# Decoder layer: self-attention, linear cross-attention and top-1 routed expert feed-forward

A Trainium2 kernel in raw Bass, and a series of changes to it. Each change is traced through the code, then its result is given.

The first phase runs token groups of 256 through a software pipeline of self-attention, cross-attention, normalisation and routing. `rounds` unrolls the first six and the last few rounds and runs the middle in a `Fori` loop of two groups each. GpSimd then scatters each group's rows from `pay` to per-expert regions of `expert_rows` by indirect DMA. In the second phase SP fetches blocks of 128 rows, TensorE, ScalarE and VectorE run the expert's two matmuls and relu, and GpSimd scatters the result to `out`. Every order between engines comes from counting semaphores: `Steps` turns a group or block number and a step name into the count to wait for, a plain integer in unrolled code and a register value inside loops.

## The inputs

The reference program's inputs, by name, type and shape:

~~~text
x: float32 [128, 64, 128]
ctx_1024: float32 [128, 64, 128]
mask_Bx1xSxS2_bf0: bool [128, 1, 64, 64]
L0_attn_qkv_w: float32 [384, 128]
L0_attn_qkv_b: float32 [384]
L0_attn_out_w: float32 [128, 128]
L0_attn_out_b: float32 [128]
L0_xattn_wq_w: float32 [128, 128]
L0_xattn_wq_b: float32 [128]
L0_xattn_wk_w: float32 [128, 128]
L0_xattn_wk_b: float32 [128]
L0_xattn_wv_w: float32 [128, 128]
L0_xattn_wv_b: float32 [128]
L0_xattn_wo_w: float32 [128, 128]
L0_xattn_wo_b: float32 [128]
L0_xattn_ln_g: float32 [128]
L0_xattn_ln_b: float32 [128]
L0_ffn_centroids: float32 [8, 128]
L0_ffn_ln_g: float32 [8, 128]
L0_ffn_ln_b: float32 [8, 128]
L0_ffn_w1: float32 [8, 512, 128]
L0_ffn_b1: float32 [8, 512]
L0_ffn_w2: float32 [8, 128, 512]
L0_ffn_b2: float32 [8, 128]
~~~

## The kernel

This version passes the check below. Parts that the changes do not touch are left out, as marked.

~~~python
from contextlib import ExitStack
import numpy as np
import concourse.bass as bass
from concourse import mybir
FP32 = mybir.dt.float32
F32R = mybir.dt.float32r
BF16 = mybir.dt.bfloat16
I32 = mybir.dt.int32
U32 = mybir.dt.uint32
ALU = mybir.AluOpType
ACT = mybir.ActivationFunctionType
AX = mybir.AxisListType
P = 128
D = 128
H, HD = 16, 8
SQ = 64
J = 2
TG = J * P
E, F = 8, 512
FC = F // P
EPS = 1e-5
NEG = -1.0e30
ROW = 136
C_A, C_B, C_R, C_C, C_AL, C_ID = range(D, D + 6)
class Steps:
    def __init__(self, sem, names, total):
        self.sem, self.names, self.next, self.total = sem, names.split(), 0, total
    def at(self, n, name):
        if isinstance(n, int):
            n = min(n, self.total - 1)
        return n * len(self.names) + (self.names.index(name) + 1)
    def done(self, name):
        assert self.names[self.next] == name, (self.names[self.next], name)
        self.next = (self.next + 1) % len(self.names)
        return self.sem, 1
class Group:
    def __init__(self, c, it=None):
        self.c, self.it = c, it
        self.n = c if it is None else it * 2 + c
        self.half = c // 2 if it is None else it + c // 2
        self.par = c % 2
    def back(self, k):
        return Group(self.c - k, self.it)
    def within(self, total):
        return self.it is not None or 0 <= self.c < total
class Block:
    def __init__(self, c, it=None, step=0):
        self.c, self.it, self.step = c, it, step
        self.n = c if it is None else it * step + c
        self.half = c // 2 if it is None else it * (step // 2) + c // 2
        self.quarter = c // 4 if it is None or step < 4 else it * (step // 4) + c // 4
    def on(self, k):
        return Block(self.c + k, self.it, self.step)
class Waits:
    passed = None
def wait_for(eng, sem, v, alone=False):
    if not isinstance(v, int):
        eng.wait_ge(sem, v)
        if alone or eng.engine in (mybir.EngineType.Pool, mybir.EngineType.SP):
            eng.sem_inc(Waits.passed, 1)
    elif v > 0:
        eng.wait_ge(sem, v)
def wait(eng, steps, n, name, alone=False):
    wait_for(eng, steps.sem, steps.at(n, name), alone)
def wait_freed(eng, g, *steps):
    for st, n, name in steps if g.it is None else steps[:1]:
        wait(eng, st, n, name)
def wait_dma(eng, sems, g, count=1):
    wait_for(eng, sems[g.par], (g.half + 1) * (16 * count))
def decoder_kernel(nc, x, ctx, mask, wself, wcross, bcol, brow, cent, w1t, lngb, b1c, w2t, b2r,
                   consts, negq, negk, padc, out):
    NB = x.shape[0]
    T = NB * SQ
    NT = T // P
    NG = NT // J
    CAP = T + P
    NBLK = NT + E
    x_rows = x.rearrange("b s d -> (b s) d")
    c_rows = ctx.rearrange("b s d -> (b s) d")
    o_rows = out.rearrange("b s d -> (b s) d")
    m_rows = mask.rearrange("b o s k -> (b o s) k").rearrange("(t p) k -> p t k", p=P)
    rows = nc.dram_tensor("expert_rows", [E * CAP + P, ROW], FP32, kind="Internal").ap()
    es = ExitStack()
    with es:
        def sb(name, shape, dt=FP32):
            return es.enter_context(nc.sbuf_tensor(name, shape, dt))
        def two(name, shape, dt=FP32):
            return [sb(f"{name}_{i}", shape, dt) for i in range(2)]
        def sem(name):
            return es.enter_context(nc.semaphore(name))
        ws = sb("ws", [P, 6, D])
        WQ, WQR, WK, WKR, WV, WO = (ws[:, i, :] for i in range(6))
# ... lines 93 to 119 left out
        tri_b = sb("tri_b", [P, P], BF16)
        ones_b = sb("ones_b", [P, P], BF16)
        half = sb("half", [P, J])
        bvx = sb("bvx", [P, P])
        w1 = sb("w1", [P, E, F])
        w2 = sb("w2", [P, E, FC, D])
        gb = sb("gb", [P, 2, E])
        b1 = sb("b1", [P, E, FC])
        b2 = sb("b2", [P, E, D])
        mk = sb("mk", [P, NT, SQ // 4], I32)
        pen = sb("pen", [P, NT])
        tokid = sb("tokid", [P, J])
        xin = two("xin", [P, J, D])
        xn = two("xn", [P, J, D])
        xT = sb("xT", [P, TG])
        t1 = two("t1_", [P, TG])
        t2 = two("t2_", [P, TG])
        qf = sb("qf", [P, TG])
        kf = sb("kf", [P, TG])
# ... lines 139 to 209 left out
        bank = [es.enter_context(nc.psum_tensor(f"bank{i}", [P, 512], FP32)) for i in range(8)]
        M = bank[0:3]
        B1 = bank[3:5]
        B2 = bank[5:7]
        BO_ = bank[7]
# ... lines 215 to 247 left out
        s_pe = sem("setup_tensor")
        s_tab = sem("block_table")
        s_zero = sem("setup_vector_zeros")
        s_pz = sem("setup_pool_zeros")
        s_mask = sem("setup_mask")
        s_chain = sem("block_table_chain")
        d_rb = [sem(f"dma_rows{i}") for i in range(4)]
        d_o = [sem(f"dma_out{i}") for i in range(2)]
        ffn = {k: Steps(sem(f"ffn_{k}"), k, NBLK) for k in
               ("pe_xT", "pe_h", "pe_hT", "pe_y", "act_xT", "act_relu", "dve_xh", "dve_h",
                "dve_yb", "dve_yo", "pool_base", "pool_id")}
        Waits.passed = sem("waits_passed")
        def wait_b(eng, kind, n):
            wait(eng, ffn[kind], n, kind)
        def wait_rows(eng, b):
            wait_for(eng, d_rb[b.c % 4], (b.quarter + 1) * 16)
        def wait_out(eng, b):
            wait_for(eng, d_o[b.c % 2], b.half * 16)
        block = es.enter_context(nc.Block())
        FIRST, TOTAL = 6, NG + 4
        LOOPS = (NG - 1 - FIRST) // 2
        def rounds(eng, one):
            for i in range(FIRST):
                one(Group(i))
            with eng.Fori(0, LOOPS) as it:
                one(Group(FIRST, it))
                one(Group(FIRST + 1, it))
            for i in range(FIRST + 2 * LOOPS, TOTAL):
                one(Group(i))
        N_CONST = 13
        @block.sync
        def _(sp):
# ... lines 280 to 292 left out
            def load(g):
                wait(sp, dv_l, g.n - 2, "n1")
                sp.dma_start(xin[g.par][:, :, :],
                             x_rows[bass.ds(g.n * TG, TG), :].rearrange("(j p) d -> p j d", j=J)
                             ).then_inc(d_x[g.par], 16)
            def one(g):
# ... lines 299 to 303 left out
                if t.within(NG):
                    wait(sp, dv_t, t.n - 2, "x1")
                    sp.dma_start(xr[t.par][:, :, :],
                                 x_rows[bass.ds(t.n * TG, TG), :].rearrange("(j p) d -> p j d", j=J)
# ... lines 308 to 330 left out
            for e in range(E):
                at = nc.sync.value_load(pri[0:1, e:e + 1], min_val=0, max_val=(e + 1) * CAP - P)
                sp.dma_start(rows[bass.ds(at, P), :], padt[:, :]).then_inc(d_pad, 16)
            sp.wait_ge(d_pad, 16 * (E + 1))
            sp.wait_ge(d_s[0], 16 * J * ((NG + 1) // 2))
            sp.wait_ge(d_s[1], 16 * J * (NG // 2))
            def fetch(b):
                wait_b(sp, "pool_id", b.n - 4)
                wait_b(sp, "dve_yo", b.n - 4)
                at = nc.sync.value_load(bti[0:1, 1, bass.ds(b.n, 1)], min_val=0, max_val=E * CAP)
                sp.dma_start(rb[b.c % 4][:, :], rows[bass.ds(at, P), :]).then_inc(d_rb[b.c % 4], 16)
            for c in range(4):
                fetch(Block(c))
# ... lines 344 to 346 left out
            for i in range(2):
                sp.wait_ge(d_o[i], 16 * NBLK // 2)
        @block.tensor
        def _(pe):
            mm, tr = nc.tensor.matmul, nc.tensor.transpose
            pe.wait_ge(d_const, 16 * N_CONST)
            pe.wait_ge(s_vec, 2)
            mm(M[0][:, 0:D], bvx[:, :], WO, start=True, stop=True).then_inc(s_pe, 1)
            pe.wait_ge(d_weights, 32)
            for e in range(E):
# ... lines 357 to 361 left out
            def one(g):
                f, s, a, t, r = g, g.back(1), g.back(2), g.back(3), g.back(4)
                F_, S_, A_, T_, R_ = (q.within(NG) for q in (f, s, a, t, r))
# ... lines 365 to 378 left out
                def pv(k):
                    j, c = k // 2, k % 2
                    wait(pe, ac_a, a.n, f"e{k}")
                    if k == 0:
                        wait(pe, dv_a, a.n - 1, "ot")
                    for i in range(8):
                        h = 8 * c + i
                        o_ = BO_[32 * (h // 4):32 * (h // 4) + 32,
                                 j * 256 + (h % 4) * SQ:j * 256 + (h % 4 + 1) * SQ]
                        last = mm(o_, vau[a.par][:, j, h, :], prob[k % 2][:, i * SQ:(i + 1) * SQ],
                                  start=True, stop=True, tile_position=(0, 32 * (h // 4)))
                    last.then_inc(*pe_a.done(f"p{k}"))
# ... lines 391 to 423 left out
                if T_:
                    wait_dma(pe, d_c, t)
                    wait_freed(pe, g, (dv_t, t.n - 1, "y1"), (ac_f, f.n - 1, "V1"))
                    for j in range(J):
                        last = tr(M[2][:, j * P:(j + 1) * P], cin[t.par][:, j, :], identf)
# ... lines 429 to 431 left out
                if F_:
                    wait(pe, ac_f, f.n, "xT")
                    wait_freed(pe, g, (dv_t, t.n, "x1"), (dv_f, f.n - 1, "q2"))
                    mm(M[0][:, 0:TG], WQ, xT[:, :], start=True, stop=True)
                    mm(M[0][:, TG:2 * TG], WQR, xT[:, :], start=True, stop=True
# ... lines 437 to 439 left out
                if T_:
                    wait(pe, dv_t, t.n, "n1")
                    wait_freed(pe, g, (ac_f, f.n, "xT"), (ac_s, s.n - 1, "m1"), (dv_r, r.n - 1, "tot"))
                    for j in range(J):
# ... lines 444 to 455 left out
                if T_:
                    wait(pe, ac_t, t.n, "cT")
                    wait_freed(pe, g, (dv_f, f.n, "q2"), (dv_t, t.n, "x1"))
                    for j in range(J):
                        last = mm(M[0][:, j * 256:(j + 1) * 256], cxT[:, j * P:(j + 1) * P],
# ... lines 461 to 470 left out
                if R_:
                    wait(pe, dv_r, r.n, "p1")
                    wait_freed(pe, g, (dv_f, f.n, "k2"), (ac_t, t.n, "cT"), (dv_t, t.n - 1, "y1"))
                    for j in range(J):
                        last = tr(M[2][:, j * P:(j + 1) * P], xp[:, j, :], identf)
# ... lines 476 to 480 left out
                if T_:
                    wait(pe, dv_t, t.n, "v")
                    for j in range(J):
                        last = mm(M[0][:, j * 256:(j + 1) * 256], v2[:, j, :], k2[:, j, :, :],
                                  start=True, stop=True)
                    last.then_inc(*pe_t.done("gram"))
                if R_:
                    wait(pe, ac_r, r.n, "xT")
                    wait_freed(pe, g, (ac_t, t.n, "Q2"), (ac_f, f.n, "xT"), (ac_s, s.n - 1, "m1"))
                    for j in range(J):
# ... lines 491 to 495 left out
                if F_:
                    wait_freed(pe, g, (ac_r, r.n, "xT"), (dv_f, f.n, "k2"))
                    for j in range(J):
                        last = mm(M[2][:, j * D:(j + 1) * D], xT[:, j * P:(j + 1) * P], WV,
                                  start=True, stop=True)
                    last.then_inc(*pe_f.done("V"))
                if T_:
                    wait(pe, dv_t, t.n, "mt")
                    for j in range(J):
                        for b in range(2):
# ... lines 506 to 515 left out
                if T_:
                    wait(pe, ac_t, t.n, "R")
                    wait(pe, ac_t, t.n, "Q2")
                    wait_freed(pe, g, (ac_f, f.n, "V1"), (ac_r, r.n, "xT"))
                    for j in range(J):
                        last = mm(M[2][:, j * 256:(j + 1) * 256], q2[:, j * P:(j + 1) * P],
# ... lines 522 to 539 left out
            def expert(b):
                return nc.tensor.value_load(bti[0:1, 0, bass.ds(b.n, 1)], min_val=0, max_val=E - 1)
            def transposed(b):
                wait_b(pe, "dve_xh", b.n)
                wait_b(pe, "act_xT", b.n - 2)
                tr(fx[b.c % 2][:, 0:P], xh[b.c % 2][:, :], identf).then_inc(*ffn["pe_xT"].done("pe_xT"))
            def hidden(b, e):
                u = b.c % 2
                wait_b(pe, "act_xT", b.n)
                wait_b(pe, "dve_h", b.n - 2)
                mm(B1[u][:, :], xhT[u][:, :], w1[:, bass.ds(e, 1), :], start=True, stop=True
                   ).then_inc(*ffn["pe_h"].done("pe_h"))
            def turned(b):
                u = b.c % 2
                wait_b(pe, "dve_h", b.n)
                wait_b(pe, "act_relu", b.n - 2)
                for c in range(FC):
                    last = tr(B2[u][:, c * P:(c + 1) * P], hs[u][:, c * P:(c + 1) * P], identf)
                last.then_inc(*ffn["pe_hT"].done("pe_hT"))
            def second(b, e):
                u = b.c % 2
                wait_b(pe, "act_relu", b.n)
                wait_b(pe, "dve_yb", b.n - 2)
                for c in range(FC):
                    last = mm(fy[u][:, 0:D], hT[u][:, c, :], w2[:, bass.ds(e, 1), c, :],
                              start=c == 0, stop=c == FC - 1)
                last.then_inc(*ffn["pe_y"].done("pe_y"))
            pe.wait_ge(s_tab, 1)
            pe.wait_ge(s_pool, 2)
            transposed(Block(0))
            hidden(Block(0), expert(Block(0)))
            def step(b):
                transposed(b.on(1))
                turned(b)
                hidden(b.on(1), expert(b.on(1)))
                second(b, expert(b))
# ... lines 576 to 584 left out
        def _(ac):
            act, cp = nc.scalar.activation, nc.scalar.copy
            def one(g):
                f, s, a, t, r = g, g.back(1), g.back(2), g.back(3), g.back(4)
                F_, S_, A_, T_, R_ = (q.within(NG) for q in (f, s, a, t, r))
                def exp(k):
                    wait(ac, pe_a, a.n, f"s{k}")
                    if k < 2:
                        wait(ac, pe_a, a.n - 1, f"p{k + 2}")
                    else:
                        wait(ac, pe_a, a.n, f"p{k - 2}")
                    act(prob[k % 2][:, :], B2[k % 2][:, :], ACT.Exp).then_inc(*ac_a.done(f"e{k}"))
                if F_:
                    wait(ac, pe_f, f.n, "xT")
# ... lines 599 to 631 left out
                if R_:
                    wait(ac, pe_r, r.n, "xT")
                    wait(ac, pe_r, r.n - 1, "aff")
                    cp(xpT[:, :], M[2][:, 0:TG]).then_inc(*ac_r.done("xT"))
                if F_:
                    wait(ac, pe_f, f.n, "V")
# ... lines 638 to 642 left out
                if R_:
                    wait(ac, dv_r, r.n, "g1")
                    wait(ac, dv_r, r.n - 1, "al1")
                    act(ea[:, :], mx8[:, :, 0], ACT.Exp, scale=-1.0).then_inc(*ac_r.done("ea"))
                if T_:
                    wait(ac, pe_t, t.n, "R")
# ... lines 649 to 662 left out
            def turned(b):
                u = b.c % 2
                wait_b(ac, "pe_xT", b.n)
                wait_b(ac, "pe_h", b.n - 2)
                cp(xhT[u][:, :], M[u][:, 0:P]).then_inc(*ffn["act_xT"].done("act_xT"))
            def relu(b):
                u = b.c % 2
                e = nc.scalar.value_load(bti[0:1, 0, bass.ds(b.n, 1)], min_val=0, max_val=E - 1)
                wait_b(ac, "pe_hT", b.n)
                wait_b(ac, "pe_y", b.n - 2)
                for c in range(FC):
                    last = act(hT[u][:, c, :], B2[u][:, c * P:(c + 1) * P], ACT.Relu,
                               bias=b1[:, bass.ds(e, 1), c])
                last.then_inc(*ffn["act_relu"].done("act_relu"))
            turned(Block(0))
            turned(Block(1))
            relu(Block(0))
            turned(Block(2))
            relu(Block(1))
            with nc.scalar.Fori(1, NBLK // 2 - 1) as it:
                turned(Block(1, it, 2))
                relu(Block(0, it, 2))
                turned(Block(2, it, 2))
                relu(Block(1, it, 2))
            turned(Block(NBLK - 1))
            relu(Block(NBLK - 2))
            relu(Block(NBLK - 1))
        @block.vector
        def _(dv):
            v = nc.vector
            def bias_norm(eng_steps, n, src, key, b, a):
                for j in range(J):
                    v.bn_stats(stat[key][:, j, :], src(j)).then_inc(*eng_steps.done(f"{b}{j}"))
                wait(dv, eng_steps, n, f"{b}1", alone=True)
                for j in range(J):
                    v.bn_aggr(mv[key][:, j, :], stat[key][:, j, :]).then_inc(*eng_steps.done(f"{a}{j}"))
            def normalise(eng_steps, dst, src, key, nm):
                for j in range(J):
                    v.tensor_scalar(dst(j), src(j), mv[key][:, j, 0:1], rs[key][:, j:j + 1],
                                    ALU.subtract, ALU.mult).then_inc(*eng_steps.done(f"{nm}{j}"))
            def norm_x(g):
                if not g.within(NG):
                    return
                wait_dma(dv, d_x, g)
                wait(dv, po_l, g.n - 1, "eps")
                wait(dv, dv_l, g.n - 1, "n1")
                bias_norm(dv_l, g.n, lambda j: xin[g.par][:, j, :], "L", "b", "a")
                wait(dv, po_l, g.n, "pow")
                wait(dv, pe_f, g.n - 2, "xT")
                normalise(dv_l, lambda j: xn[g.par][:, j, :], lambda j: xin[g.par][:, j, :], "L", "n")
            def one(g):
                f, s, a, t, r = g, g.back(1), g.back(2), g.back(3), g.back(4)
                F_, S_, A_, T_, R_ = (q.within(NG) for q in (f, s, a, t, r))
                def row_max(k):
                    j, c = k // 2, k % 2
                    wait(dv, pe_s, s.n, f"s{k}")
                    wait(dv, dv_s, s.n - 1, "lo")
                    v.tensor_reduce(mx[:, j, 8 * c:8 * c + 8],
                                    B1[c][:, :].rearrange("p (h k) -> p h k", k=SQ), AX.X, ALU.max
                                    ).then_inc(*dv_s.done(f"m{k}"))
                if T_:
                    wait(dv, pe_t, t.n, "out")
                    wait(dv, po_t, t.n, "xb")
                    wait(dv, po_t, t.n - 1, "x1b")
                    wait(dv, dv_t, t.n - 1, "x2")
                    v.tensor_tensor(x1[:, :, :].rearrange("p j d -> p (j d)"), M[0][:, 0:TG],
                                    xr[t.par][:, :, :].rearrange("p j d -> p (j d)"), ALU.add
                                    ).then_inc(*dv_t.done("x1"))
                    wait(dv, dv_t, t.n, "x1")
                    bias_norm(dv_t, t.n, lambda j: x1[:, j, :], "T", "b", "a")
                if R_:
                    px = pay[r.par]
                    wait(dv, dv_t, r.n, "x2")
                    bias_norm(dv_r, r.n, lambda j: px[:, j, 0:D], "R", "b", "a")
                if T_:
                    wait(dv, po_t, t.n, "pow")
                    wait(dv, po_t, t.n - 1, "xnb")
                    wait(dv, dv_t, t.n - 1, "y1")
                    normalise(dv_t, lambda j: xn1[:, j, :], lambda j: x1[:, j, :], "T", "n")
                if R_:
# ... lines 743 to 795 left out
                if T_:
# ... lines 797 to 799 left out
                    for b in range(2):
                        rows_ = slice(64 * b, 64 * b + 64)
                        v.tensor_tensor(k2[rows_, :, b, :], kv[rows_, :, 0, :],
                                        BK2[rows_].unsqueeze(1).broadcast_to((64, J, D)), ALU.add
                                        ).then_inc(*dv_t.done(f"k{b}"))
                    v.tensor_tensor(v2[:, :, :], kv[:, :, 1, :], BV2.unsqueeze(1).broadcast_to((P, J, D)),
                                    ALU.add).then_inc(*dv_t.done("v"))
                if F_:
                    wait(dv, po_f, f.n, "kf")
# ... lines 809 to 836 left out
                if T_:
                    wait(dv, pe_t, t.n, "gram")
                    wait(dv, pe_t, t.n - 1, "R")
                    v.tensor_tensor(mt2[:, :, :, :].rearrange("p j b d -> p (j b) d"),
                                    M[0][:, :].rearrange("p (a d) -> p a d", d=D),
                                    headmask.unsqueeze(1).broadcast_to((P, 2 * J, D)), ALU.mult
                                    ).then_inc(*dv_t.done("mt"))
                if R_:
                    wait(dv, pe_r, r.n, "aff")
                    v.tensor_copy(aff[:, :, :].rearrange("p j e -> p (j e)"), M[1][:, 0:J * E]
                                  ).then_inc(*dv_r.done("aff"))
                    wait(dv, dv_r, r.n, "aff")
                    wait(dv, ac_r, r.n - 1, "ea", alone=True)
                    for j in range(J):
                        v.max(mx8[:, j, :], aff[:, j, :]).then_inc(*dv_r.done(f"g{j}"))
                    wait(dv, dv_r, r.n, "g1", alone=True)
                    for j in range(J):
                        v.max_index(ix8[:, j, :], mx8[:, j, :], aff[:, j, :]).then_inc(*dv_r.done(f"i{j}"))
                    wait(dv, dv_r, r.n, "i1")
                    v.tensor_copy(idf[:, :], ix8[:, :, 0]).then_inc(*dv_r.done("idf"))
                    wait(dv, dv_r, r.n, "idf")
                    v.tensor_scalar(idf[:, :], idf[:, :], float(E - 1), None, ALU.min
                                    ).then_inc(*dv_r.done("idm"))
                    wait(dv, dv_r, r.n, "idm")
                    for j in range(J):
# ... lines 862 to 865 left out
                if R_:
                    wait(dv, ac_r, r.n, "ea")
                    v.tensor_scalar(ea1[:, :], ea[:, :], 1.0, None, ALU.add).then_inc(*dv_r.done("al1"))
                    wait(dv, dv_r, r.n, "al1")
                    v.reciprocal(px[:, :, C_AL], ea1[:, :]).then_inc(*dv_r.done("al"))
# ... lines 871 to 880 left out
                if R_:
# ... lines 882 to 890 left out
                    wait(dv, dv_r, r.n, "pr")
                    v.tensor_reduce(slf[:, :], rk[:, :, :], AX.X, ALU.add).then_inc(*dv_r.done("sl"))
                    wait(dv, dv_r, r.n, "sl")
                    v.scalar_tensor_tensor(slf[:, :], idf[:, :], float(CAP), slf[:, :], ALU.mult, ALU.add
# ... lines 895 to 904 left out
                if T_:
                    wait(dv, pe_t, t.n, "o2")
                    wait(dv, po_t, t.n, "xnb")
                    wait(dv, dv_t, t.n - 1, "z1")
                    o2v = M[2][:, :].rearrange("p (j b d) -> p j b d", j=J, b=2)
                    for b in range(2):
                        rows_ = slice(64 * b, 64 * b + 64)
                        v.tensor_tensor(y1[rows_, :, :], o2v[rows_, :, b, :], xn1[rows_, :, :], ALU.add
                                        ).then_inc(*dv_t.done(f"y{b}"))
                    wait(dv, dv_t, t.n, "y1")
                    bias_norm(dv_t, t.n, lambda j: y1[:, j, :], "U", "c", "d")
                norm_x(g.back(-1))
# ... lines 917 to 924 left out
                        v.tensor_scalar(qex[:, :, i, :], qst[s.par][:, :, :].bitcast(FP32),
                                        own4s[:, i:i + 1], None, ALU.mult).then_inc(*dv_s.done(f"e{i}"))
                if T_:
                    wait(dv, po_t, t.n, "zg")
                    wait_dma(dv, d_s, t.back(2), J)
                    v.tensor_tensor(pay[t.par][:, :, 0:D], yn[:, :, :], x1[:, :, :], ALU.add
                                    ).then_inc(*dv_t.done("x2"))
            for i in range(2):
                v.memset(qst[i][:, :, :].bitcast(FP32), 0.0)
                v.memset(qz[i][:, :, :, :].bitcast(FP32), 0.0)
                v.memset(vau[i][:, :, :, :], 0.0)
                v.memset(pay[i][:, :, :], 0.0)
            v.memset(khi[:, :, :].bitcast(FP32), 0.0)
            v.memset(klo[:, :, :].bitcast(FP32), 0.0)
            v.memset(cnt[:, :, :], 0.0)
            v.memset(ones_b[:, :], 1.0).then_inc(s_zero, 1)
            dv.wait_ge(s_zero, 1)
            dv.wait_ge(d_const, 16 * N_CONST)
            for i in range(2):
                for b in range(2):
                    v.memset(vau[i][64 * b:64 * b + 64, :, :, 16 * b + HD:16 * b + HD + 1], 1.0)
            v.tensor_copy(tokid[:, :], tok0)
            v.tensor_copy(negq_b[:, :], nqf[:, :])
            v.tensor_copy(negk_b[:, :], nkf[:, :])
            v.tensor_copy(ident_b[:, :], identf)
            v.tensor_copy(tri_b[:, :], trif).then_inc(s_vec, 1)
            v.tensor_copy(bvx[:, :], bc[:, 5:6].broadcast_to((P, P))).then_inc(s_vec, 1)
            dv.wait_ge(s_pe, 1)
            v.tensor_tensor(BO, M[0][:, 0:D], BO, ALU.add).then_inc(s_vec, 1)
            dv.wait_ge(s_vec, 3)
            v.tensor_reduce(pen[:, :], mk[:, :, :], AX.X, ALU.max).then_inc(s_mask, 1)
            dv.wait_ge(s_mask, 1)
            v.tensor_scalar(pen[:, :], pen[:, :], -3.0e38, 1.0e38, ALU.mult, ALU.mult).then_inc(s_mask, 1)
            dv.wait_ge(s_mask, 2)
            v.tensor_scalar(pen[:, :], pen[:, :], 0.0, None, ALU.mult).then_inc(s_mask, 1)
            dv.wait_ge(s_pe, 2)
            v.tensor_tensor(b1[:, :, :].rearrange("p e c -> p (e c)"), M[1][:, 0:E * FC],
                            b1[:, :, :].rearrange("p e c -> p (e c)"), ALU.add).then_inc(s_vec, 1)
            dv.wait_ge(s_vec, 4)
            dv.wait_ge(s_mask, 3)
            dv.wait_ge(s_pool, 1)
            norm_x(Group(0))
            rounds(nc.vector, one)
            cs = [0]
            def link(ins):
                cs[0] += 1
                ins.then_inc(s_chain, 1)
                dv.wait_ge(s_chain, cs[0])
            dv.wait_ge(dv_r.sem, dv_r.at(NG - 1, "nx"))
            link(v.tensor_scalar(nbf[:, :], cnt[:, 0, :], float(P - 1), None, ALU.add))
            link(v.tensor_copy(ti[:, :], nbf[:, :]))
# ... lines 976 to 994 left out
            def rows_in(b):
                q = b.c % 4
                wait_rows(dv, b)
                wait_b(dv, "pe_xT", b.n - 2)
                v.tensor_scalar(xh[b.c % 2][:, :], rb[q][:, 0:D], rb[q][:, C_A:C_A + 1],
                                rb[q][:, C_B:C_B + 1], ALU.mult, ALU.add
                                ).then_inc(*ffn["dve_xh"].done("dve_xh"))
            def hidden(b):
                u = b.c % 2
                wait_b(dv, "pe_h", b.n)
                wait_b(dv, "pe_hT", b.n - 2)
                v.tensor_copy(hs[u][:, :], B1[u][:, :]).then_inc(*ffn["dve_h"].done("dve_h"))
            def finish(b, e):
                u, q = b.c % 2, b.c % 4
                wait_b(dv, "pe_y", b.n)
                v.tensor_tensor(yb[u][:, :], [M[2], BO_][u][:, 0:D], b2[:, bass.ds(e, 1), :], ALU.add
                                ).then_inc(*ffn["dve_yb"].done("dve_yb"))
                wait_b(dv, "dve_yb", b.n)
                wait_b(dv, "pool_base", b.n)
                wait_out(dv, b)
                v.scalar_tensor_tensor(yo[u][:, :], yb[u][:, :], rb[q][:, C_AL:C_AL + 1], bs[q][:, :],
                                       ALU.mult, ALU.add).then_inc(*ffn["dve_yo"].done("dve_yo"))
            def step(b):
                if b.it is not None or b.c + 2 < NBLK:
                    rows_in(b.on(2))
                e = nc.vector.value_load(bti[0:1, 0, bass.ds(b.n, 1)], min_val=0, max_val=E - 1)
                if b.it is not None or b.c + 1 < NBLK:
                    hidden(b.on(1))
                finish(b, e)
            rows_in(Block(0))
            rows_in(Block(1))
            hidden(Block(0))
            for c in range(4):
                step(Block(c))
            with nc.vector.Fori(1, NBLK // 4 - 1) as it:
                for u in range(4):
# ... lines 1031 to 1034 left out
        def _(po):
            v = nc.gpsimd
            def inv_std(steps, n, key, waits, tail=""):
                waits()
                v.tensor_scalar(ve[key][:, :], mv[key][:, :, 1], EPS, None, ALU.add
                                ).then_inc(*steps.done("eps" + tail))
                wait(po, steps, n, "eps" + tail)
                v.tensor_tensor(rs[key][:, :], ve[key][:, :], half[:, :], ALU.pow
                                ).then_inc(*steps.done("pow" + tail))
            def norm_x(g):
                if not g.within(NG):
                    return
                def waits():
                    wait(po, dv_l, g.n, "a1")
                    wait(po, dv_l, g.n - 1, "n1")
                inv_std(po_l, g.n, "L", waits)
            def one(g):
                f, s, a, t, r = g, g.back(1), g.back(2), g.back(3), g.back(4)
                F_, S_, A_, T_, R_ = (q.within(NG) for q in (f, s, a, t, r))
                if T_:
                    wait_dma(po, d_xr, t)
                    v.tensor_tensor(xr[t.par][:, :, :], xr[t.par][:, :, :],
                                    BO.unsqueeze(1).broadcast_to((P, J, D)), ALU.add
                                    ).then_inc(*po_t.done("xb"))
                    inv_std(po_t, t.n, "T", lambda: wait(po, dv_t, t.n, "a1"))
                if R_:
                    inv_std(po_r, r.n, "R", lambda: (wait(po, dv_r, r.n, "a1"), wait(po, dv_r, r.n - 1, "R")))
# ... lines 1062 to 1084 left out
                if T_:
                    wait(po, pe_t, t.n, "xT")
                    wait(po, dv_t, t.n, "n1")
                    v.tensor_tensor(xn1[:, :, :], xn1[:, :, :], BO2.unsqueeze(1).broadcast_to((P, J, D)),
                                    ALU.add).then_inc(*po_t.done("xnb"))
                    v.tensor_tensor(x1[:, :, :], x1[:, :, :], LNB.unsqueeze(1).broadcast_to((P, J, D)),
                                    ALU.add).then_inc(*po_t.done("x1b"))
                if R_:
# ... lines 1093 to 1095 left out
                    for j in range(J):
                        v.indirect_dma_start(
                            out=rows, out_offset=bass.IndirectOffsetOnAxis(ap=sli[r.par][:, j:j + 1], axis=0),
                            in_=pay[r.par][:, j, :], in_offset=None).then_inc(d_s[r.par], 16)
                if T_:
                    inv_std(po_t, t.n, "U", lambda: (wait(po, dv_t, t.n, "d1"), wait(po, dv_t, t.n - 1, "z1")), "2")
                norm_x(g.back(-1))
                if T_:
                    wait(po, dv_t, t.n, "z1")
                    v.tensor_tensor(yn[:, :, :], yn[:, :, :], LNG.unsqueeze(1).broadcast_to((P, J, D)),
                                    ALU.mult).then_inc(*po_t.done("zg"))
# ... lines 1107 to 1133 left out
            def step(b):
                u, q = b.c % 2, b.c % 4
                wait_rows(po, b)
                wait_b(po, "dve_yo", b.n - 4)
                v.tensor_scalar(bs[q][:, :], rb[q][:, 0:D], rb[q][:, C_R:C_R + 1], rb[q][:, C_C:C_C + 1],
                                ALU.mult, ALU.add).then_inc(*ffn["pool_base"].done("pool_base"))
                wait_out(po, b)
                v.tensor_copy(idi[u][:, :], rb[q][:, C_ID:C_ID + 1]).then_inc(*ffn["pool_id"].done("pool_id"))
            def scatter(b):
                u = b.c % 2
                wait_b(po, "pool_id", b.n)
                wait_b(po, "dve_yo", b.n)
                v.indirect_dma_start(
                    out=o_rows, out_offset=bass.IndirectOffsetOnAxis(ap=idi[u][:, 0:1], axis=0),
                    in_=yo[u][:, :], in_offset=None, bounds_check=T - 1, oob_is_err=False
                ).then_inc(d_o[u], 16)
            step(Block(0))
            for c in range(4):
# ... lines 1152 to 1161 left out
def _constants(nb):
    t = nb * SQ
    p = np.arange(P)
    half = HD // 2
    inv = (1.0 / np.float32(10000.0) ** (np.arange(half, dtype=np.float32) / half)).astype(np.float32)
    ang = np.outer(np.arange(SQ, dtype=np.float32), inv).astype(np.float32)
    cos = np.cos(ang).T[p % half]
    sin = np.sin(ang).T[p % half] * np.where(p % HD < half, -1.0, 1.0)[:, None]
    scale = 1.0 / np.sqrt(np.float64(HD))
    dk = float(np.float32(np.sqrt(np.float16(HD))) + np.float32(1e-8))
    own = (p[:, None] // HD == p[None, :] // HD) / dk
    own4 = (p[:, None] % 32) // HD == np.arange(4)
    own4s = np.where(p[:, None] < 96, own4, p[:, None] % 4 == np.arange(4))
    nblk = t // P + E
    rep = lambda a: np.broadcast_to(a, (P, len(a)))
    cols = [cos * scale, sin * scale, cos, sin, own, np.eye(P), own4, own4s, rep(np.arange(E)),
            p[:, None] + P * np.arange(J), p[:, None] < p[None, :], rep(np.arange(nblk))]
    consts = np.concatenate([np.asarray(c, np.float32) for c in cols], axis=1)
    q = p % SQ
    later = np.arange(SQ)[None, :] > q[:, None]
    negq = np.tile(np.where(later, NEG, 0.0), (1, 8)).astype(np.float32)
    earlier = np.arange(SQ)[None, :] < q[:, None]
    negk = np.tile(np.where(earlier, NEG, 0.0), (1, 8)).astype(np.float32)
    pad = np.zeros((P, ROW), np.float32)
    pad[:, C_ID] = t + p
    return consts, negq, negk, pad
def kernel(x, ctx_1024, mask_Bx1xSxS2_bf0, L0_attn_qkv_w, L0_attn_qkv_b, L0_attn_out_w, L0_attn_out_b,
# ... lines 1189 to 1194 left out
    qkv, qb = a(L0_attn_qkv_w), a(L0_attn_qkv_b)
    partner = np.arange(D) ^ (HD // 2)
    wq, wk, wv = qkv[:D], qkv[D:2 * D], qkv[2 * D:]
    bq, bk, bv = qb[:D], qb[D:2 * D], qb[2 * D:]
    wself = np.stack([w.T for w in (wq, wq[partner], wk, wk[partner], wv, a(L0_attn_out_w))], axis=1)
    wcross = np.stack([a(w).T for w in (L0_xattn_wq_w, L0_xattn_wk_w, L0_xattn_wv_w, L0_xattn_wo_w)], axis=1)
    bcol = np.stack([bq, bq[partner], bk, bk[partner], a(L0_xattn_wq_b), bv], axis=1)
    brow = np.concatenate([a(L0_attn_out_b), a(L0_xattn_wo_b), a(L0_xattn_ln_g), a(L0_xattn_ln_b),
                           a(L0_xattn_wk_b), a(L0_xattn_wv_b)])
    consts, negq, negk, pad = _constants(x.shape[0])
    arrays = {
        "x": a(x), "ctx": a(ctx_1024), "mask": a(mask_Bx1xSxS2_bf0).view(np.int32),
        "wself": wself, "wcross": wcross, "bcol": bcol, "brow": brow,
        "cent": a(L0_ffn_centroids).T,
        "w1t": a(L0_ffn_w1).transpose(2, 0, 1),
        "lngb": np.stack([a(L0_ffn_ln_g).T, a(L0_ffn_ln_b).T], axis=1),
        "b1c": a(L0_ffn_b1).reshape(E, FC, P).transpose(2, 0, 1),
        "w2t": a(L0_ffn_w2).reshape(E, D, FC, P).transpose(3, 0, 2, 1),
        "b2r": a(L0_ffn_b2).reshape(-1),
        "consts": consts, "negq": negq, "negk": negk, "padc": pad,
    }
    arrays = {f"in_{n}": np.ascontiguousarray(v) for n, v in arrays.items()}
    nc = bacc.Bacc("TRN2", target_bir_lowering=False, num_devices=1)
    args = [nc.dram_tensor(n, v.shape, mybir.dt.from_np(v.dtype), kind="ExternalInput").ap()
            for n, v in arrays.items()]
    args.append(nc.dram_tensor("out", x.shape, FP32, kind="ExternalOutput").ap())
# ... lines 1221 to 1224 left out
~~~

## The check

Each version is built for the chip and then run in the instruction-level simulator with its race detector on. The run must end, and the outputs must be finite and agree with the reference within bounds. A version can fail by a data race (a PSUM bank conflict among them), a semaphore race, a deadlock, NaN or inf, wrong values, a read of memory that it has not written, or a refusal by the build. The simulator fills memory that was never written with NaN and refuses most reads of bytes that still belong to an earlier tile.

## Change 1, to the kernel above

~~~diff
--- before.py
+++ after.py
@@ -51,13 +51,11 @@
         self.quarter = c // 4 if it is None or step < 4 else it * (step // 4) + c // 4
     def on(self, k):
         return Block(self.c + k, self.it, self.step)
-class Waits:
-    passed = None
 def wait_for(eng, sem, v, alone=False):
     if not isinstance(v, int):
         eng.wait_ge(sem, v)
         if alone or eng.engine in (mybir.EngineType.Pool, mybir.EngineType.SP):
-            eng.sem_inc(Waits.passed, 1)
+            eng.wait_ge(sem, 1)
     elif v > 0:
         eng.wait_ge(sem, v)
 def wait(eng, steps, n, name, alone=False):
@@ -126,7 +124,7 @@
         gb = sb("gb", [P, 2, E])
         b1 = sb("b1", [P, E, FC])
         b2 = sb("b2", [P, E, D])
-        mk = sb("mk", [P, NT, SQ // 4], I32)
+        mk = sb("mk", [P, NT, SQ], mybir.dt.uint8)
         pen = sb("pen", [P, NT])
         tokid = sb("tokid", [P, J])
         xin = two("xin", [P, J, D])
@@ -254,9 +252,8 @@
         d_rb = [sem(f"dma_rows{i}") for i in range(4)]
         d_o = [sem(f"dma_out{i}") for i in range(2)]
         ffn = {k: Steps(sem(f"ffn_{k}"), k, NBLK) for k in
-               ("pe_xT", "pe_h", "pe_hT", "pe_y", "act_xT", "act_relu", "dve_xh", "dve_h",
+               ("pe_xT", "pe_h", "pe_hT", "pe_y", "act_xT", "act_relu", "dve_xh", "dve_h", "dve_relu",
                 "dve_yb", "dve_yo", "pool_base", "pool_id")}
-        Waits.passed = sem("waits_passed")
         def wait_b(eng, kind, n):
             wait(eng, ffn[kind], n, kind)
         def wait_rows(eng, b):
@@ -553,12 +550,14 @@
                 u = b.c % 2
                 wait_b(pe, "dve_h", b.n)
                 wait_b(pe, "act_relu", b.n - 2)
+                wait_b(pe, "dve_relu", b.n - 2)
                 for c in range(FC):
                     last = tr(B2[u][:, c * P:(c + 1) * P], hs[u][:, c * P:(c + 1) * P], identf)
                 last.then_inc(*ffn["pe_hT"].done("pe_hT"))
             def second(b, e):
                 u = b.c % 2
                 wait_b(pe, "act_relu", b.n)
+                wait_b(pe, "dve_relu", b.n)
                 wait_b(pe, "dve_yb", b.n - 2)
                 for c in range(FC):
                     last = mm(fy[u][:, 0:D], hT[u][:, c, :], w2[:, bass.ds(e, 1), c, :],
@@ -670,7 +669,7 @@
                 e = nc.scalar.value_load(bti[0:1, 0, bass.ds(b.n, 1)], min_val=0, max_val=E - 1)
                 wait_b(ac, "pe_hT", b.n)
                 wait_b(ac, "pe_y", b.n - 2)
-                for c in range(FC):
+                for c in range(2):
                     last = act(hT[u][:, c, :], B2[u][:, c * P:(c + 1) * P], ACT.Relu,
                                bias=b1[:, bass.ds(e, 1), c])
                 last.then_inc(*ffn["act_relu"].done("act_relu"))
@@ -952,7 +951,7 @@
             dv.wait_ge(s_pe, 1)
             v.tensor_tensor(BO, M[0][:, 0:D], BO, ALU.add).then_inc(s_vec, 1)
             dv.wait_ge(s_vec, 3)
-            v.tensor_reduce(pen[:, :], mk[:, :, :], AX.X, ALU.max).then_inc(s_mask, 1)
+            v.tensor_reduce(pen[:, :], mk[:, :, :].bitcast(I32), AX.X, ALU.max).then_inc(s_mask, 1)
             dv.wait_ge(s_mask, 1)
             v.tensor_scalar(pen[:, :], pen[:, :], -3.0e38, 1.0e38, ALU.mult, ALU.mult).then_inc(s_mask, 1)
             dv.wait_ge(s_mask, 2)
@@ -1004,6 +1003,14 @@
                 wait_b(dv, "pe_h", b.n)
                 wait_b(dv, "pe_hT", b.n - 2)
                 v.tensor_copy(hs[u][:, :], B1[u][:, :]).then_inc(*ffn["dve_h"].done("dve_h"))
+            def relu(b, e):
+                u = b.c % 2
+                wait_b(dv, "pe_hT", b.n)
+                wait_b(dv, "pe_y", b.n - 2)
+                for c in range(2, FC):
+                    last = v.tensor_scalar(hT[u][:, c, :], B2[u][:, c * P:(c + 1) * P],
+                                           b1[:, bass.ds(e, 1), c], 0.0, ALU.add, ALU.max)
+                last.then_inc(*ffn["dve_relu"].done("dve_relu"))
             def finish(b, e):
                 u, q = b.c % 2, b.c % 4
                 wait_b(dv, "pe_y", b.n)
@@ -1018,6 +1025,7 @@
                 if b.it is not None or b.c + 2 < NBLK:
                     rows_in(b.on(2))
                 e = nc.vector.value_load(bti[0:1, 0, bass.ds(b.n, 1)], min_val=0, max_val=E - 1)
+                relu(b, e)
                 if b.it is not None or b.c + 1 < NBLK:
                     hidden(b.on(1))
                 finish(b, e)
@@ -1203,7 +1211,7 @@
                            a(L0_xattn_wk_b), a(L0_xattn_wv_b)])
     consts, negq, negk, pad = _constants(x.shape[0])
     arrays = {
-        "x": a(x), "ctx": a(ctx_1024), "mask": a(mask_Bx1xSxS2_bf0).view(np.int32),
+        "x": a(x), "ctx": a(ctx_1024), "mask": a(mask_Bx1xSxS2_bf0).view(np.uint8),
         "wself": wself, "wcross": wcross, "bcol": bcol, "brow": brow,
         "cent": a(L0_ffn_centroids).T,
         "w1t": a(L0_ffn_w1).transpose(2, 0, 1),
~~~

The change replaces the `Waits.passed` increment with a second wait on the same semaphore, loads `mk` as bytes read as `I32`, and moves half of `hT`'s relu to VectorE under a new `dve_relu` count. Two things are to be checked: whether `turned` and `second` on TensorE wait for both relu halves of `B2[u]` and `hT[u]`, and whether `eng.wait_ge(sem, 1)` keeps every loop wait effective.

`turned` waits for `act_relu` and `dve_relu` at `b.n - 2` before it refills `B2[u]`, and `second` waits for both at `b.n` before it reads `hT[u]`. ScalarE raises its count once per block and VectorE raises its own once, so TensorE comes after both halves. `eng.wait_ge(sem, 1)` follows a wait for at least 1 on the same semaphore, so it cannot block and the first wait keeps its force.

What is left is the two readers against each other. `B2 = bank[5:7]`, so `B2[u]` is one bank of 512 columns on 128 partitions. ScalarE reads columns 0 to 255 and VectorE 256 to 511, each after the same `pe_hT` and `pe_y` counts. For block 0, `pe_hT` tells VectorE only that ScalarE has finished `turned(Block(0))`, because TensorE's `hidden` waited for `act_xT`. VectorE's `relu` has no wait on `act_relu`, so both engines may read bank 5 at once. The Trainium skill, "PSUM — Partial Sum Buffer", counts two readers of one bank and quadrant as a collision, disjoint columns included.

Verdict: it fails with a data race.

Result: the version failed with a data race.

~~~text
PsumBankConflict: PSUM bank conflict (core 0): DVE READ(bank5) and the earlier Activation READ(bank5) both use PSUM bank 5, partitions 0-31, and nothing orders them: the earlier instruction is Activation instruction #579 and engine DVE is only synchronized with Activation instructions through #577. Two engines may not access one 2048-byte PSUM bank within the same 32-partition quadrant at the same time, reads included and whether or not their bytes overlap (here partitions 0-127 on Activation and 0-127 on DVE): the bank is one single-ported RAM per partition and the hardware does not arbitrate. On trn2 the NEFF runs to completion and NRT reports TRAINIUM_NC_ERROR_TYPE_PSUM_COLLISION (NRT_EXEC_COMPLETED_WITH_ERR, code 1004), a colliding read can return corrupted data and a colliding Activation or DVE write is mostly dropped; measured for every pairing of a PE write, an Activation read or write and a DVE read or write in one block, clean across quadrants and across banks. Order the two with a semaphore wait, or put them on different banks. (neuron-cc's scheduler fences such pairs, in a pass concourse does not run; Tile serializes the accesses to each PSUM bank.)
[cut]
~~~

## Change 2, to the kernel above

~~~diff
--- before.py
+++ after.py
@@ -51,22 +51,17 @@
         self.quarter = c // 4 if it is None or step < 4 else it * (step // 4) + c // 4
     def on(self, k):
         return Block(self.c + k, self.it, self.step)
-class Waits:
-    passed = None
-def wait_for(eng, sem, v, alone=False):
-    if not isinstance(v, int):
-        eng.wait_ge(sem, v)
-        if alone or eng.engine in (mybir.EngineType.Pool, mybir.EngineType.SP):
-            eng.sem_inc(Waits.passed, 1)
-    elif v > 0:
-        eng.wait_ge(sem, v)
-def wait(eng, steps, n, name, alone=False):
-    wait_for(eng, steps.sem, steps.at(n, name), alone)
+def wait(eng, steps, n, name):
+    v = steps.at(n, name)
+    if not (isinstance(v, int) and v <= 0):
+        eng.wait_ge(steps.sem, v)
 def wait_freed(eng, g, *steps):
     for st, n, name in steps if g.it is None else steps[:1]:
         wait(eng, st, n, name)
 def wait_dma(eng, sems, g, count=1):
-    wait_for(eng, sems[g.par], (g.half + 1) * (16 * count))
+    v = (g.half + 1) * (16 * count)
+    if not (isinstance(v, int) and v <= 0):
+        eng.wait_ge(sems[g.par], v)
 def decoder_kernel(nc, x, ctx, mask, wself, wcross, bcol, brow, cent, w1t, lngb, b1c, w2t, b2r,
                    consts, negq, negk, padc, out):
     NB = x.shape[0]
@@ -126,7 +121,7 @@
         gb = sb("gb", [P, 2, E])
         b1 = sb("b1", [P, E, FC])
         b2 = sb("b2", [P, E, D])
-        mk = sb("mk", [P, NT, SQ // 4], I32)
+        mk = sb("mk", [P, NT, SQ], mybir.dt.uint8)
         pen = sb("pen", [P, NT])
         tokid = sb("tokid", [P, J])
         xin = two("xin", [P, J, D])
@@ -254,15 +249,16 @@
         d_rb = [sem(f"dma_rows{i}") for i in range(4)]
         d_o = [sem(f"dma_out{i}") for i in range(2)]
         ffn = {k: Steps(sem(f"ffn_{k}"), k, NBLK) for k in
-               ("pe_xT", "pe_h", "pe_hT", "pe_y", "act_xT", "act_relu", "dve_xh", "dve_h",
+               ("pe_xT", "pe_h", "pe_hT", "pe_y", "act_xT", "act_relu", "dve_xh", "dve_h", "dve_relu",
                 "dve_yb", "dve_yo", "pool_base", "pool_id")}
-        Waits.passed = sem("waits_passed")
         def wait_b(eng, kind, n):
             wait(eng, ffn[kind], n, kind)
         def wait_rows(eng, b):
-            wait_for(eng, d_rb[b.c % 4], (b.quarter + 1) * 16)
+            eng.wait_ge(d_rb[b.c % 4], (b.quarter + 1) * 16)
         def wait_out(eng, b):
-            wait_for(eng, d_o[b.c % 2], b.half * 16)
+            v = b.half * 16
+            if not (isinstance(v, int) and v <= 0):
+                eng.wait_ge(d_o[b.c % 2], v)
         block = es.enter_context(nc.Block())
         FIRST, TOTAL = 6, NG + 4
         LOOPS = (NG - 1 - FIRST) // 2
@@ -670,7 +666,7 @@
                 e = nc.scalar.value_load(bti[0:1, 0, bass.ds(b.n, 1)], min_val=0, max_val=E - 1)
                 wait_b(ac, "pe_hT", b.n)
                 wait_b(ac, "pe_y", b.n - 2)
-                for c in range(FC):
+                for c in range(2):
                     last = act(hT[u][:, c, :], B2[u][:, c * P:(c + 1) * P], ACT.Relu,
                                bias=b1[:, bass.ds(e, 1), c])
                 last.then_inc(*ffn["act_relu"].done("act_relu"))
@@ -693,7 +689,7 @@
             def bias_norm(eng_steps, n, src, key, b, a):
                 for j in range(J):
                     v.bn_stats(stat[key][:, j, :], src(j)).then_inc(*eng_steps.done(f"{b}{j}"))
-                wait(dv, eng_steps, n, f"{b}1", alone=True)
+                wait(dv, eng_steps, n, f"{b}1")
                 for j in range(J):
                     v.bn_aggr(mv[key][:, j, :], stat[key][:, j, :]).then_inc(*eng_steps.done(f"{a}{j}"))
             def normalise(eng_steps, dst, src, key, nm):
@@ -846,10 +842,10 @@
                     v.tensor_copy(aff[:, :, :].rearrange("p j e -> p (j e)"), M[1][:, 0:J * E]
                                   ).then_inc(*dv_r.done("aff"))
                     wait(dv, dv_r, r.n, "aff")
-                    wait(dv, ac_r, r.n - 1, "ea", alone=True)
+                    wait(dv, ac_r, r.n - 1, "ea")
                     for j in range(J):
                         v.max(mx8[:, j, :], aff[:, j, :]).then_inc(*dv_r.done(f"g{j}"))
-                    wait(dv, dv_r, r.n, "g1", alone=True)
+                    wait(dv, dv_r, r.n, "g1")
                     for j in range(J):
                         v.max_index(ix8[:, j, :], mx8[:, j, :], aff[:, j, :]).then_inc(*dv_r.done(f"i{j}"))
                     wait(dv, dv_r, r.n, "i1")
@@ -933,7 +929,6 @@
                 v.memset(qst[i][:, :, :].bitcast(FP32), 0.0)
                 v.memset(qz[i][:, :, :, :].bitcast(FP32), 0.0)
                 v.memset(vau[i][:, :, :, :], 0.0)
-                v.memset(pay[i][:, :, :], 0.0)
             v.memset(khi[:, :, :].bitcast(FP32), 0.0)
             v.memset(klo[:, :, :].bitcast(FP32), 0.0)
             v.memset(cnt[:, :, :], 0.0)
@@ -952,7 +947,7 @@
             dv.wait_ge(s_pe, 1)
             v.tensor_tensor(BO, M[0][:, 0:D], BO, ALU.add).then_inc(s_vec, 1)
             dv.wait_ge(s_vec, 3)
-            v.tensor_reduce(pen[:, :], mk[:, :, :], AX.X, ALU.max).then_inc(s_mask, 1)
+            v.tensor_reduce(pen[:, :], mk[:, :, :].bitcast(I32), AX.X, ALU.max).then_inc(s_mask, 1)
             dv.wait_ge(s_mask, 1)
             v.tensor_scalar(pen[:, :], pen[:, :], -3.0e38, 1.0e38, ALU.mult, ALU.mult).then_inc(s_mask, 1)
             dv.wait_ge(s_mask, 2)
@@ -1004,6 +999,14 @@
                 wait_b(dv, "pe_h", b.n)
                 wait_b(dv, "pe_hT", b.n - 2)
                 v.tensor_copy(hs[u][:, :], B1[u][:, :]).then_inc(*ffn["dve_h"].done("dve_h"))
+            def relu(b, e):
+                u = b.c % 2
+                wait_b(dv, "pe_hT", b.n)
+                wait_b(dv, "pe_y", b.n - 2)
+                for c in range(2, FC):
+                    last = v.tensor_scalar(hT[u][:, c, :], B2[u][:, c * P:(c + 1) * P],
+                                           b1[:, bass.ds(e, 1), c], 0.0, ALU.add, ALU.max)
+                last.then_inc(*ffn["dve_relu"].done("dve_relu"))
             def finish(b, e):
                 u, q = b.c % 2, b.c % 4
                 wait_b(dv, "pe_y", b.n)
@@ -1018,6 +1021,7 @@
                 if b.it is not None or b.c + 2 < NBLK:
                     rows_in(b.on(2))
                 e = nc.vector.value_load(bti[0:1, 0, bass.ds(b.n, 1)], min_val=0, max_val=E - 1)
+                relu(b, e)
                 if b.it is not None or b.c + 1 < NBLK:
                     hidden(b.on(1))
                 finish(b, e)
@@ -1203,7 +1207,7 @@
                            a(L0_xattn_wk_b), a(L0_xattn_wv_b)])
     consts, negq, negk, pad = _constants(x.shape[0])
     arrays = {
-        "x": a(x), "ctx": a(ctx_1024), "mask": a(mask_Bx1xSxS2_bf0).view(np.int32),
+        "x": a(x), "ctx": a(ctx_1024), "mask": a(mask_Bx1xSxS2_bf0).view(np.uint8),
         "wself": wself, "wcross": wcross, "bcol": bcol, "brow": brow,
         "cent": a(L0_ffn_centroids).T,
         "w1t": a(L0_ffn_w1).transpose(2, 0, 1),
~~~

The change issues each wait without the `Waits.passed` increment, loads `mk` as bytes, drops the memset of `pay`, and moves half of the relu to VectorE under `dve_relu`. Two things are to be checked: whether every column of `pay` that the indirect DMA sends has been written, and whether TensorE's `second` and `turned` are ordered after VectorE's `relu` on `hT[u]` and `B2[u]`.

A row of `pay` has `ROW = 136` columns. `pay[t.par][:, :, 0:D]` fills columns 0 to 127, and `range(D, D + 6)` names 128 to 133. Columns 134 and 135 have no name; `v.memset(pay[i][:, :, :], 0.0)`, now gone, covered them. GpSimd's `indirect_dma_start` sends `in_=pay[r.par][:, j, :]`, all 136 columns, so for group 0 it reads two columns of `pay[0]` that hold nothing written. The readers of `rb` take columns 0 to 127 and the six named ones, so on a chip these stray words would not reach the output; the simulator refuses the read.

VectorE's `relu` raises `dve_relu`, yet `second` waits for `act_relu` and `dve_yb`, and `turned` for `dve_h` and `act_relu`. TensorE can therefore read chunks 2 and 3 of `hT[u]` too early, and ScalarE and VectorE read `B2[u]` unordered. This second fault is met later: SP fetches expert rows only after its waits on `d_s` have counted every dispatch scatter, so the read of `pay` comes first.

Verdict: it reads memory that it has not written, or goes out of bounds.

Result: the version read memory that it had not written, or went out of bounds.

~~~text
RuntimeError: Attempt to read data for sbuf tensor pay_0 (id: 79) accessed memory that's partially uninitialized
~~~

## Change 3, to the kernel above

~~~diff
--- before.py
+++ after.py
@@ -51,13 +51,11 @@
         self.quarter = c // 4 if it is None or step < 4 else it * (step // 4) + c // 4
     def on(self, k):
         return Block(self.c + k, self.it, self.step)
-class Waits:
-    passed = None
 def wait_for(eng, sem, v, alone=False):
     if not isinstance(v, int):
         eng.wait_ge(sem, v)
         if alone or eng.engine in (mybir.EngineType.Pool, mybir.EngineType.SP):
-            eng.sem_inc(Waits.passed, 1)
+            eng.wait_ge(sem, 1)
     elif v > 0:
         eng.wait_ge(sem, v)
 def wait(eng, steps, n, name, alone=False):
@@ -126,7 +124,7 @@
         gb = sb("gb", [P, 2, E])
         b1 = sb("b1", [P, E, FC])
         b2 = sb("b2", [P, E, D])
-        mk = sb("mk", [P, NT, SQ // 4], I32)
+        mk = sb("mk", [P, NT, SQ], mybir.dt.uint8)
         pen = sb("pen", [P, NT])
         tokid = sb("tokid", [P, J])
         xin = two("xin", [P, J, D])
@@ -256,7 +254,6 @@
         ffn = {k: Steps(sem(f"ffn_{k}"), k, NBLK) for k in
                ("pe_xT", "pe_h", "pe_hT", "pe_y", "act_xT", "act_relu", "dve_xh", "dve_h",
                 "dve_yb", "dve_yo", "pool_base", "pool_id")}
-        Waits.passed = sem("waits_passed")
         def wait_b(eng, kind, n):
             wait(eng, ffn[kind], n, kind)
         def wait_rows(eng, b):
@@ -931,7 +928,7 @@
                                     ).then_inc(*dv_t.done("x2"))
             for i in range(2):
                 v.memset(qst[i][:, :, :].bitcast(FP32), 0.0)
-                v.memset(qz[i][:, :, :, :].bitcast(FP32), 0.0)
+                v.memset(qz[i][:, :, :].bitcast(FP32), 0.0)
                 v.memset(vau[i][:, :, :, :], 0.0)
                 v.memset(pay[i][:, :, :], 0.0)
             v.memset(khi[:, :, :].bitcast(FP32), 0.0)
@@ -1203,7 +1200,7 @@
                            a(L0_xattn_wk_b), a(L0_xattn_wv_b)])
     consts, negq, negk, pad = _constants(x.shape[0])
     arrays = {
-        "x": a(x), "ctx": a(ctx_1024), "mask": a(mask_Bx1xSxS2_bf0).view(np.int32),
+        "x": a(x), "ctx": a(ctx_1024), "mask": a(mask_Bx1xSxS2_bf0).view(np.uint8),
         "wself": wself, "wcross": wcross, "bcol": bcol, "brow": brow,
         "cent": a(L0_ffn_centroids).T,
         "w1t": a(L0_ffn_w1).transpose(2, 0, 1),
~~~

The change replaces the `Waits.passed` increment with a second wait on the same semaphore, loads the mask into `mk` as bytes, and clears `qz[i]` through a three-index slice. Two things are to be checked: whether a maximum over the bytes of `mk` leads to the same `pen` as one over its words, and whether `eng.wait_ge(sem, 1)` can stand in for the increment after each register-valued wait.

`SQ // 4` words held the 64 one-byte flags of a row; `mk` now holds the same row as 64 bytes. `tensor_reduce` along `AX.X` gives 0 when every flag is 0 and at least 1 when one is set, over bytes or over words. The next `tensor_scalar` multiplies by -3.0e38 and 1.0e38: zero stays zero, and anything from 1 up overflows to minus infinity. The multiplication by 0.0 then gives zero or NaN. `pen` depends only on zero against nonzero, so it is unchanged. `qz[i][:, :, :]` leaves the last dimension whole, so the memset covers the same elements.

`wait_for` only incremented `Waits.passed`; the order came from `eng.wait_ge(sem, v)` in front of it, which stays. In the rounds `n = it * 2 + c` starts at 6, stages go back by at most 4 and waits by at most 2 more, so `n` is at least 0 and `at` returns at least 1. SP and GpSimd unroll a `for c in range(4)` before their block loops, so there `b.n - 4` is at least 0 too. The DMA waits ask for 16 or more. Once such a wait passes, the condition of `eng.wait_ge(sem, 1)` is already true, and it cannot block.

Verdict: it passes the check.

Result: the version passed the check.

## Change 4, on top of change 3

~~~diff
--- before.py
+++ after.py
@@ -252,14 +252,16 @@
         d_rb = [sem(f"dma_rows{i}") for i in range(4)]
         d_o = [sem(f"dma_out{i}") for i in range(2)]
         ffn = {k: Steps(sem(f"ffn_{k}"), k, NBLK) for k in
-               ("pe_xT", "pe_h", "pe_hT", "pe_y", "act_xT", "act_relu", "dve_xh", "dve_h",
+               ("pe_xT", "pe_h", "pe_hT", "pe_y", "act_xT", "act_relu", "dve_xh", "dve_h", "dve_relu",
                 "dve_yb", "dve_yo", "pool_base", "pool_id")}
         def wait_b(eng, kind, n):
             wait(eng, ffn[kind], n, kind)
         def wait_rows(eng, b):
-            wait_for(eng, d_rb[b.c % 4], (b.quarter + 1) * 16)
+            eng.wait_ge(d_rb[b.c % 4], (b.quarter + 1) * 16)
         def wait_out(eng, b):
-            wait_for(eng, d_o[b.c % 2], b.half * 16)
+            v = b.half * 16
+            if not (isinstance(v, int) and v <= 0):
+                eng.wait_ge(d_o[b.c % 2], v)
         block = es.enter_context(nc.Block())
         FIRST, TOTAL = 6, NG + 4
         LOOPS = (NG - 1 - FIRST) // 2
@@ -928,7 +930,7 @@
                                     ).then_inc(*dv_t.done("x2"))
             for i in range(2):
                 v.memset(qst[i][:, :, :].bitcast(FP32), 0.0)
-                v.memset(qz[i][:, :, :].bitcast(FP32), 0.0)
+                v.memset(qz[i][:, :, :, :].bitcast(FP32), 0.0)
                 v.memset(vau[i][:, :, :, :], 0.0)
                 v.memset(pay[i][:, :, :], 0.0)
             v.memset(khi[:, :, :].bitcast(FP32), 0.0)
@@ -949,7 +951,7 @@
             dv.wait_ge(s_pe, 1)
             v.tensor_tensor(BO, M[0][:, 0:D], BO, ALU.add).then_inc(s_vec, 1)
             dv.wait_ge(s_vec, 3)
-            v.tensor_reduce(pen[:, :], mk[:, :, :], AX.X, ALU.max).then_inc(s_mask, 1)
+            v.tensor_reduce(pen[:, :], mk[:, :, :].bitcast(I32), AX.X, ALU.max).then_inc(s_mask, 1)
             dv.wait_ge(s_mask, 1)
             v.tensor_scalar(pen[:, :], pen[:, :], -3.0e38, 1.0e38, ALU.mult, ALU.mult).then_inc(s_mask, 1)
             dv.wait_ge(s_mask, 2)
~~~

The change makes `wait_rows` and `wait_out` issue one plain `wait_ge`, adds a `dve_relu` entry to `ffn`, and respells the `qz` memset and the `mk` reduction. Two things are to be checked: whether GpSimd's single register-valued waits on `d_rb` and `d_o` still guard `rb`, `bs` and `idi` inside its loop, and whether no engine waits on `dve_relu` without a matching increment.

`fetch` adds 16 to `d_rb[b.c % 4]` once per four blocks, and `wait_rows` asks for `(b.quarter + 1) * 16`, which is block `b`'s own transfer. `fetch` for block `b + 4` first awaits `pool_id` and `dve_yo` of block `b`, so one transfer per semaphore is in flight. The Trainium skill, "DMA: Bandwidth & Descriptors", states that the full 16 means all data landed. `bs[q]` is rewritten after `dve_yo` of `b.n - 4`. Before `idi[u]` is rewritten, `wait_out` asks for `b.half * 16`, the `half` earlier scatters of that parity. The dropped second wait asked the same semaphore for 1, less than any of these, so the single `wait_ge` guards as much. Integer values of 0 are still skipped.

The new key only creates a semaphore and its `Steps`. TensorE's `turned` awaits `dve_h` and `act_relu`, and `second` awaits `act_relu` and `dve_yb`. The version it starts from had no such key, so no unchanged line can look it up, and the diff adds no lookup. No increment is owed, and ScalarE still writes all four chunks of `hT[u]`.

Verdict: it passes the check.

Result: the version passed the check.
